# A change to a kernel

A Trainium2 kernel in raw Bass. Each change is traced through the code before it is run; then its result is given, and at the end why.

## The inputs

From the reference program:

~~~python
kernel_name = 'mk_decoder_preln_d1_seqx_r8_90e990'
~~~

The reference program's inputs, by name, type and shape:

~~~text
x: float32 [1, 1024, 128]
ctx_1024: float32 [1, 6404, 128]
L0_attn_down_w: float32 [128, 64]
L0_attn_down_b: float32 [64]
L0_attn_up_w: float32 [64, 128]
L0_attn_up_b: float32 [128]
L0_attn_norm1_w: float32 [64]
L0_attn_norm2_w: float32 [128]
L0_attn_qkv1_w: float32 [32, 96]
L0_attn_qkv1_b: float32 [96]
L0_attn_proj1_w: float32 [32, 32]
L0_attn_proj1_b: float32 [32]
L0_attn_rpb1: float32 [19, 8]
L0_attn_qkv2_w: float32 [32, 96]
L0_attn_qkv2_b: float32 [96]
L0_attn_proj2_w: float32 [32, 32]
L0_attn_proj2_b: float32 [32]
L0_attn_rpb2: float32 [39, 8]
L0_attn_ffn_w1: float32 [128, 256]
L0_attn_ffn_b1: float32 [256]
L0_attn_ffn_w2: float32 [256, 128]
L0_attn_ffn_b2: float32 [128]
L0_xattn_Wq: float32 [128, 128]
L0_ffn_router_w: float32 [128, 8]
L0_ffn_router_b: float32 [8]
L0_ffn_sw1: float32 [128, 256]
L0_ffn_sb1: float32 [256]
L0_ffn_sw2: float32 [256, 128]
L0_ffn_sb2: float32 [128]
L0_ffn_rw1: float32 [8, 128, 256]
L0_ffn_rb1: float32 [8, 256]
L0_ffn_rw2: float32 [8, 256, 128]
L0_ffn_rb2: float32 [8, 128]
~~~

## The kernel

This version passes the check below. Parts that the changes do not touch are left out, as marked.

~~~python
from contextlib import ExitStack
import concourse.bass as bass
from concourse import mybir
F32 = mybir.dt.float32
F32R = mybir.dt.float32r
BF16 = mybir.dt.bfloat16
I32 = mybir.dt.int32
U32 = mybir.dt.uint32
ALU = mybir.AluOpType
ACT = mybir.ActivationFunctionType
AX = mybir.AxisListType
P = 128
T = 1024
D = 128
NT = T // P
HALVES = 2
TH = NT // HALVES
CH = T // HALVES
# ... lines 19 to 21 left out
HID = 256
NC = HID // P
E = 8
EX = E + 1
TOP = 2
ST = TOP * 4 + E - 1
SG = 4
TW = HID + NC * D + NC
# ... lines 30 to 42 left out
PARTS = (slice(0, FRONT), slice(FRONT, NT))
# ... lines 44 to 51 left out
NV = V_EB1 + EX * NC
# ... lines 53 to 64 left out
L_STEPS = L_TILES + ST
# ... lines 66 to 71 left out
def decoder_layer(nc, x, xT, ctx, first, consts, proj_up, up_w, qkv_w, bias, late, moe_w1, moe_w2,
                  moe_b2, moe_tile, rows_dram, mix_dram, out):
    with ExitStack() as stack:
# ... lines 75 to 78 left out
        ps = stack.enter_context(nc.psum_tensor("ps", [P, 8, 512], F32))
        x_sb = sb("x_sb", [P, NT, D])
# ... lines 81 to 91 left out
        ffn_w2_sb = late_sb[:, L_FFN2:L_TILES].rearrange("p (c n) -> p c n", c=NC)
# ... lines 93 to 100 left out
        moe_w2_sb = sb("moe_w2_sb", [P, EX, NC, D])
# ... lines 102 to 106 left out
        minus_half = sb("minus_half", [P, NT])
# ... lines 108 to 110 left out
        st = sb("st", [P, NT, 6])
        mv = sb("mv", [P, NT, 2])
        rstd0 = sb("rstd0", [P, NT])
        xn = sb("xn", [P, NT, D])
        xs = sb("xs", [P, NT, D])
        xi = sb("xi", [P, NT, DI])
        xi2 = sb("xi2", [P, NT, DI])
        xi_sq = sb("xi_sq", [P, NT, DI + 1])
        ss = sb("ss", [P, NT])
        rstd1 = sb("rstd1", [P, NT])
# ... lines 121 to 133 left out
        ffn_hids = sb("ffn_hids", [P, 2, NC, CH])
        ffn_hid = [ffn_hids[:, h] for h in range(2)]
        bias_sb = ffn_hids[0:BIAS_ROWS].rearrange("p a c n -> p (a c n)")[:, 0:BIAS_COLS]
        hid = sb("hid", [P, DEEP, NC, CH])
# ... lines 138 to 145 left out
        v_sb = sb("v_sb", [P, NT, D])
        pr = sb("pr", [P, 2, T])
        prT = sb("prT", [P, 2, T])
        nmx = sb("nmx", [P, NT])
        den = sb("den", [P, NT])
        rden = sb("rden", [P, NT])
        xfT = [sb(f"xfT_{h}", [P, CH]) for h in range(2)]
        mv3 = sb("mv3", [P, NT, 2])
        rstd4 = sb("rstd4", [P, NT])
# ... lines 155 to 177 left out
        past = spare[:, 128:128 + ST * E].rearrange("p (j e) -> p j e", e=E)
        tile_f = sb("tile_f", [P, ST])
        tile_i = sb("tile_i", [P, ST], I32)
        free20 = prod[1][:].rearrange("p d n -> p (d n)")
        xg = free20[:, 0:ST * D].rearrange("p (j d) -> p j d", d=D)
        xgT = free20[:, ST * D:2 * ST * D]
        hid_s = xn[:].rearrange("p t d -> p (t d)")[:, 0:3 * NC * P].rearrange("p (a c n) -> p a c n", a=3, c=NC)
# ... lines 185 to 188 left out
        acc = sb("acc", [P, NT, D])
# ... lines 190 to 194 left out
        winT = [hid[0:C + 1].rearrange("p a c n -> p (a c n)")[:, 0:HALVES * XCOLS],
                prT[0:C + 1].rearrange("p a n -> p (a n)")[:, 0:HALVES * XCOLS]]
        w1_hi = sb("w1_hi", [P, EX, HID], F32R)
        w1_lo = sb("w1_lo", [P, EX, HID], F32R)
        with ExitStack() as early:
            hT, sq = [None] * HALVES, [None] * HALVES
            for h in range(HALVES):
                hT[h] = early.enter_context(nc.sbuf_tensor(f"hT_{h}", [P, CH], F32))
                sq[h] = early.enter_context(nc.sbuf_tensor(f"sq_{h}", [P, TH, D], F32))
        xf_hi, xf_lo = [None] * HALVES, [None] * HALVES
        for h in range(HALVES):
# ... lines 206 to 226 left out
        xf_high_ready = sem("xf_high_ready")
# ... lines 228 to 293 left out
        x2_ready = sem("x2_ready")
# ... lines 295 to 298 left out
        xfT_ready = sem("xfT_ready")
        lg_ps = sem("lg_ps")
        lg_ready = sem("lg_ready")
# ... lines 302 to 307 left out
        moe_h_ready = sem("moe_h_ready")
# ... lines 309 to 318 left out
        ld_sorted = [sem(f"ld_sorted_{g}") for g in range(-(-ST // SG))]
        ld_tile = [sem(f"ld_tile_{n}") for n in range(RING)]
        sorted_ps = sem("sorted_ps")
        sorted_ready = sem("sorted_ready")
        tile_h_ps = sem("tile_h_ps")
        tile_h_ready = sem("tile_h_ready")
        tile_ps = sem("tile_ps")
        tile_ready = sem("tile_ready")
# ... lines 327 to 355 left out
        GROUPS = [(a, min(a + SG, ST)) for a in range(0, ST, SG)]
# ... lines 357 to 360 left out
        LAST = (HALVES - 1, EX - 1)
# ... lines 362 to 370 left out
        def pT_parts(t):
            if t < 4:
                return [("act" if t % 2 else "dve", 0, t + 1)]
            return [("dve", 0, 4), ("act", 4, t + 1)]
# ... lines 375 to 380 left out
        def pT_count(t, engine):
            return sum(e == engine for u in range(t + 1) for e, _, _ in pT_parts(u))
# ... lines 383 to 396 left out
        def parts_before(t):
            return sum(len(pT_parts(u)) for u in range(t))
        @block.sync
        def _(sp):
# ... lines 401 to 414 left out
            def load_tile(j):
                sp.wait_ge(tiles_ready, 1)
                if j < RING:
                    sp.wait_ge(wv_ready[1], HD * HALVES)
                    sp.wait_ge(xc_tok_ps, HALVES)
# ... lines 420 to 426 left out
            def load_sorted():
                sp.wait_ge(scattered, 16 * TOP * TH)
                sp.wait_ge(wv_ps[1], HALVES)
                for g, (a, z) in enumerate(GROUPS):
                    sp.dma_start(xg[:, a:z, :], rows_v[:, a:z, :]).then_inc(ld_sorted[g], 16)
            def store_mix(g):
                a, z = GROUPS[g]
                sp.wait_ge(tile_ready, z)
                sp.dma_start(mix_v[:, a:z, :], xg[:, a:z, :]).then_inc(mix_stored, 16)
            sp.wait_ge(cleared, 5)
            sp.wait_ge(ld_moe, 32)
            sp.dma_start(rows_v, spread(zeros[:], 1, ST)).then_inc(rows_clear, 16)
# ... lines 439 to 443 left out
            for g in range(len(GROUPS)):
                for j in range(RING + g * SG, min(RING + (g + 1) * SG, ST)):
# ... lines 446 to 448 left out
            for h in range(HALVES):
# ... lines 450 to 455 left out
            sp.wait_ge(stored, 16 * NT)
        @block.gpsimd
        def _(pool):
# ... lines 459 to 476 left out
            def xs_begin():
# ... lines 478 to 480 left out
                step(pool.tensor_tensor(xs[:], x_sb[:], spread(rows_sb[:, R_B2:R_B2 + D], 1, NT), ALU.add))
            def xn_tiles():
                pool.wait_ge(rstd0_ready, 2)
                for t in range(NT):
# ... lines 485 to 500 left out
            def clear():
# ... lines 502 to 504 left out
                for h in range(HALVES):
# ... lines 506 to 523 left out
            def gather():
                pool.wait_ge(mix_stored, 16 * len(GROUPS))
                pool.wait_ge(wv_ps[0], HALVES)
# ... lines 527 to 586 left out
        def _(act):
# ... lines 588 to 677 left out
            def ffn_gelu(h, c):
                act.wait_ge(ffn_h_ps, h * NC + c + 1)
                act.activation(ffn_hid[h][:, c, :], ps[:, bank(h, c), :], ACT.Gelu,
# ... lines 681 to 693 left out
            def pT_copy(t):
                for n, (engine, a, z) in enumerate(pT_parts(t)):
                    if engine == "act":
# ... lines 697 to 699 left out
                        else:
                            act.wait_ge(qkv_ps[1], 2 * HALVES)
                        act.activation(prT[:, t % 2, a * P:z * P], ps[:, pT_bank(t, n), 0:(z - a) * P],
                                       ACT.Copy).then_inc(pT_act, 1)
            def xfT_copy(h, n):
# ... lines 705 to 707 left out
                act.activation(xfT[h][:, a * P:z * P], ps[:, at, k * P:(k + z - a) * P],
                               ACT.Copy).then_inc(xfT_ready, 1)
            def xf_high(h, n):
# ... lines 711 to 714 left out
                act.activation(xf_hi[h][:, a * P:z * P], ps[:, at, k * P:(k + z - a) * P],
                               ACT.Copy).then_inc(xf_high_ready, 1)
            def router_exp(h):
                act.wait_ge(lg_ready, h + 1)
                act.activation(lg[h][:], lg[h][:], ACT.Exp).then_inc(lexp_ready, 1)
            def wT_copy(h):
                act.wait_ge(wT_ps, h + 1)
                if h:
                    act.wait_ge(b2_ps, h)
                act.activation(wT[h][:], ps[0:EX, slot_bank(bias_slot(h)), :], ACT.Copy).then_inc(wT_ready, 1)
            def sorted_copy(g):
                a, z = GROUPS[g]
                act.wait_ge(sorted_ps, g + 1)
                act.wait_ge(wv_ps[1], HALVES)
                act.activation(xgT[:, a * P:z * P], ps[:, sorted_bank(g), 0:(z - a) * P],
                               ACT.Copy).then_inc(sorted_ready, 1)
            def tile_gelu(j):
                act.wait_ge(tile_h_ps, j + 1)
                act.wait_ge(xp_ready, HALVES)
# ... lines 734 to 740 stand in the diff
                act.wait_ge(moe_h_ps, k * NC + c + 1)
                if k >= DEEP:
                    act.wait_ge(moe_ps, k - DEEP + 1)
                else:
                    act.wait_ge(qkv_ps[0], HALVES)
                i = V_EB1 + e * NC + c
                act.activation(hid[:, k % DEEP, c, :], ps[:, c, :], ACT.Gelu,
                               bias=cols_sb[:, i:i + 1]).then_inc(moe_h_ready, 1)
            half_copy()
            downc_copy()
            wqc_copy()
            bias_split()
            window_cols(0, 0)
            window_cols(0, 1)
            window_cols(1, 1)
# ... lines 756 to 778 left out
            ot_copy(1, 1)
            softmax(0)
            ot_copy(0, 1)
            xc20_copy(1)
            softmax(1)
            pT_copy(1)
            softmax(2)
            xp_squares(1)
            softmax(3)
            pT_copy(3)
            hT_copy(1)
            ffn_gelu(1, 0)
            ffn_gelu(1, 1)
            xfT_copy(0, 0)
            xf_high(0, 0)
# ... lines 794 to 852 stand in the diff
        def _(dve):
            steps = [0]
            def step(ins):
                steps[0] += 1
                ins.then_inc(dve_step, 1)
            def settle():
                dve.wait_ge(dve_step, steps[0])
            def win_margins(b):
                a, z = BRANCHES[b]["first"]
                cut = BRANCHES[b]["windows"][0] * BRANCHES[b]["w"] - a
                dve.memset(winT[b][0:C, 0:a], 0.0)
                dve.memset(winT[b][0:C, a + cut:XCOLS + z + cut], 0.0)
                dve.memset(winT[b][0:C, XCOLS + z + T:2 * XCOLS], 0.0).then_inc(win_clear, 1)
                dve.memset(winT[b][C:C + 1, :], 1.0).then_inc(win_clear, 1)
            def mean_eps():
# ... lines 868 to 1002 left out
            def row_max(t):
                h = t // TH
                dve.wait_ge(s_ps, t + 1)
                step(dve.tensor_reduce(nmx[:, t:t + 1], score_cols(t), AX.X, ALU.max, negate=True))
                settle()
                dve.wait_ge(rstd3_ready, h + 1)
                dve.tensor_tensor(nmx[:, t:t + 1], nmx[:, t:t + 1], rstd3[h][:, t % TH:t % TH + 1],
                                  ALU.mult).then_inc(max_ready, 1)
            def pT_copy(t):
                for n, (engine, a, z) in enumerate(pT_parts(t)):
                    if engine == "dve":
# ... lines 1014 to 1016 left out
                        else:
                            dve.wait_ge(qkv_ps[1], 2 * HALVES)
                        dve.tensor_copy(prT[:, t % 2, a * P:z * P],
                                        ps[:, pT_bank(t, n), 0:(z - a) * P]).then_inc(pT_dve, 1)
            def x2_tile(t):
# ... lines 1022 to 1026 left out
                dve.scalar_tensor_tensor(x2[h][:, t % TH, :], value_cols(t), rden[:, t:t + 1],
                                         x1[h][:, t % TH, :], ALU.mult, ALU.add).then_inc(x2_ready, 1)
            def x2_moments(t):
                h = t // TH
                dve.wait_ge(x2_ready, t + 1)
                step(dve.bn_stats(st2[h][:, t % TH, :], x2[h][:, t % TH, :]))
                settle()
                dve.bn_aggr(mv3[:, t, :], st2[h][:, t % TH, :]).then_inc(stats3, 1)
# ... lines 1035 to 1040 left out
            def xf_low(h, n):
                a, z = XF_PARTS[n]
                dve.wait_ge(xf_high_ready, 2 * h + n + 1)
                dve.wait_ge(xfT_ready, 2 * h + n + 1)
                dve.tensor_tensor(xf_lo[h][:, a * P:z * P], xfT[h][:, a * P:z * P],
                                  xf_hi[h][:, a * P:z * P].bitcast(F32), ALU.subtract).then_inc(xf_low_ready, 1)
            def router_logits(h):
                dve.wait_ge(lg_ps, h + 1)
                logits = ps[:, bank(h, 3), 0:TH * E].rearrange("p (t e) -> p t e", t=TH)
                step(dve.tensor_tensor(lg[h][:], logits, spread(rows_sb[:, R_RB:R_RB + E], 1, TH), ALU.add))
                settle()
                step(dve.tensor_reduce(lmx[h][:], lg[h][:], AX.X, ALU.max))
                settle()
                dve.tensor_tensor(lg[h][:], lg[h][:], spread(lmx[h][:], 2, E), ALU.subtract).then_inc(lg_ready, 1)
            def router(h):
                dve.wait_ge(lexp_ready, h + 1)
                step(dve.tensor_reduce(lsum[h][:], lg[h][:], AX.X, ALU.add))
                settle()
                step(dve.reciprocal(lmx[h][:], lsum[h][:]))
                settle()
                step(dve.tensor_tensor(lg[h][:], lg[h][:], spread(lmx[h][:], 2, E), ALU.mult))
                settle()
                for op, dst in ((ALU.is_gt, gt[h]), (ALU.is_equal, eq[h])):
                    step(dve.tensor_tensor(dst[:].rearrange("p t (e f) -> p t e f", e=E), spread(lg[h][:], 2, E),
                                           spread(lg[h][:], 3, E), op))
                settle()
                step(dve.tensor_tensor(eq[h][:], eq[h][:], spread(tri_sb, 1, TH), ALU.mult))
                settle()
                step(dve.tensor_tensor(gt[h][:], gt[h][:], eq[h][:], ALU.add))
                settle()
                step(dve.tensor_reduce(eq[h][:, :, 0:E], gt[h][:].rearrange("p t (e f) -> p t e f", e=E), AX.X, ALU.add))
                settle()
                if h == 0:
                    dve.wait_ge(tri_ready, 2)
                    dve.tensor_scalar(chosen16[:, 0:TH, :], eq[h][:, :, 0:E], float(TOP), None,
                                      ALU.is_lt).then_inc(chosen_ready, 1)
                dve.scalar_tensor_tensor(wts[h][:, :, 1:EX], eq[h][:, :, 0:E], 2.0, lg[h][:], ALU.is_lt, ALU.mult)\
                   .then_inc(wts_ready, 1)
            def token_picks():
                for k in range(TOP):
                    step(dve.tensor_scalar(picks[:, k], eq[0][:, :, 0:E], float(k), None, ALU.is_equal))
                settle()
                step(dve.tensor_tensor(picked, picks[:], spread(lg[0][:], 1, TOP), ALU.mult))
                settle()
                step(dve.tensor_reduce(gates[:], picked, AX.X, ALU.add))
            def token_places():
                dve.wait_ge(counts_ps, 1)
                counts = ps[:, 3, 0:(TH + 1) * E].rearrange("p (t e) -> p t e", e=E)
                step(dve.tensor_tensor(over, spread(counts[:, TH, :], 2, 4), spread(steps_sb, 1, E), ALU.is_gt))
                settle()
                step(dve.tensor_reduce(size[:], over, AX.X, ALU.add))
                settle()
                step(dve.tensor_tensor(sizes, tri_sb.rearrange("p (e f) -> p e f", e=E), spread(size[:], 1, E), ALU.mult))
                settle()
                step(dve.tensor_reduce(begin[:], sizes, AX.X, ALU.add))
                settle()
                dve.scalar_tensor_tensor(place[:], spread(begin[:], 1, TH), float(P), counts[:, 0:TH, :], ALU.mult,
                                         ALU.add).then_inc(counts_taken, 1)
                dve.wait_ge(counts_taken, 1)
                step(dve.tensor_tensor(picked, picks[:], spread(place[:], 1, TOP), ALU.mult))
                settle()
                step(dve.tensor_reduce(place_f[:], picked, AX.X, ALU.add))
                settle()
                dve.tensor_copy(place_u[:], place_f[:]).then_inc(place_ready, 1)
            def tile_experts():
                step(dve.tensor_tensor(end[:], begin[:], size[:], ALU.add))
                settle()
                step(dve.tensor_tensor(past, spread(end[:], 1, ST), spread(tiles_sb, 2, E), ALU.is_le))
                settle()
                step(dve.tensor_reduce(tile_f[:], past, AX.X, ALU.add))
                settle()
                dve.tensor_scalar(tile_i[:], tile_f[:], float(E - 1), None, ALU.min).then_inc(tiles_ready, 1)
# ... lines 1113 to 1119 stand in the diff
                for t in range(TH):
                    step(dve.scalar_tensor_tensor(acc[:, t, :], mixed[:, 0, t, :], gates[:, 0, t:t + 1], acc[:, t, :],
                                                  ALU.mult, ALU.add))
                settle()
                for t in range(TH):
                    dve.scalar_tensor_tensor(acc[:, t, :], mixed[:, 1, t, :], gates[:, 1, t:t + 1], acc[:, t, :],
                                             ALU.mult, ALU.add).then_inc(mix_done, 1)
            def shared_add(h):
                dve.wait_ge(xf_ready, TH * (h + 1))
                dve.wait_ge(x2_ready, TH * (h + 1))
                dve.wait_ge(moe_ps, dense(h, 0) + 1)
                dve.tensor_tensor(x2[h], ps[:, slot_bank(slot(h, 0)), :].rearrange("p (t d) -> p t d", t=TH), x2[h],
                                  ALU.add).then_inc(moe_taken, TH)
            def bias_add(h):
                n = bias_slot(h)
                dve.wait_ge(b2_ps, h + 1)
                dve.wait_ge(moe_taken, n * TH)
                dve.tensor_tensor(x2[h], ps[:, slot_bank(n), :].rearrange("p (t d) -> p t d", t=TH), x2[h],
                                  ALU.add).then_inc(moe_taken, TH)
            def moe_add(h, e):
                n = slot(h, e)
                if e == 1:
                    dve.wait_ge(wts_ready, h + 1)
                dve.wait_ge(moe_taken, n * TH)
                if (h, e) != LAST:
                    dve.wait_ge(moe_ps, dense(h, e) + 1)
                for t in range(TH):
                    g = h * TH + t
                    if (h, e) == LAST:
                        dve.wait_ge(last_ps, t + 1)
                    dve.scalar_tensor_tensor(acc[:, g, :], output_cols(h, e, t), wts[h][:, t, e:e + 1],
                                             acc[:, g, :], ALU.mult, ALU.add).then_inc(moe_taken, 1)
# ... lines 1152 to 1215 left out
            row_max(0)
            row_max(1)
            pT_copy(0)
            xc_add(1)
            row_max(2)
            xp_add(1)
            x2_tile(0)
            row_max(3)
            pT_copy(2)
            x2_tile(1)
            x2_moments(0)
            xp_norm(1)
            x2_tile(2)
            x2_moments(1)
            x2_moments(2)
            x2_tile(3)
            x2_moments(3)
            x2_norm(0)
            x2_norm(1)
            x2_norm(2)
# ... lines 1236 to 1296 stand in the diff
        @block.tensor
        def _(pe):
            def mm(dst, lhs, rhs, start=True, stop=True):
                return pe.matmul(dst, lhs, rhs, start=start, stop=stop)
            def idle_columns(n):
                pe.wait_ge(cleared, 1)
                zeros = pu[0][:].rearrange("p i d -> p (i d)")
                for _ in range(n):
                    mm(ps[:, 6, :], zeros[:, 0:P], zeros)
            def centre():
                pe.wait_ge(ld_down, 16)
                mm(ps[:, 7, 0:DI], down_sb[:, DI:DI + P], down_sb[:, 0:DI]).then_inc(setup_ps, 1)
            def query_centre():
                pe.wait_ge(ld_down, 16)
                pe.wait_ge(ld_ctx, 16)
                pe.wait_ge(downc_ready, 1)
                mm(ps[:, 7, DI:DI + P], wqT_sb, down_sb[:, DI:DI + P]).then_inc(wqc_ps, 1)
            def xi_rows(n):
                pe.wait_ge(ld_xT[n], 16)
                pe.wait_ge(downc_ready, 1)
                for t in range(PARTS[n].start, PARTS[n].stop):
                    at = (t - PARTS[n].start) * DI
                    last = mm(ps[:, XI_BANK[n], at:at + DI], xT_sb[:, t * P:(t + 1) * P], downc[:])
                last.then_inc(xi_ps, 1)
            def keys(a):
# ... lines 1322 to 1324 left out
                last = mm(ps[:, 6 + a, :], wqT_sb, ctxT_sb[:, a * 512:(a + 1) * 512])
                if a == 1:
                    last.then_inc(k_ps, 1)
            def channels(b, n):
# ... lines 1329 to 1331 left out
                elif b == 0:
# ... lines 1333 to 1345 left out
            def qkv_rows(h):
# ... lines 1347 to 1352 left out
                for i in range(br["w"]):
                    for g in range(br["groups"]):
                        last = mm(ps[g * s:(g + 1) * s, 4 * h + 1, i * n:(i + 1) * n], cols[:, i, :],
                                  qkvw_sb[:, g * n:(g + 1) * n])
                last.then_inc(qkv_ps[0], 1)
            def qkv_columns(h, a):
                qkv_waits(1, h)
                at = h * XCOLS + 320 * a
                mm(ps[:, 4 * h + a, 0:320], qkvw_sb[:, QKV:QKV + P], winT[1][:, at:at + 320]).then_inc(qkv_ps[1], 1)
            def scores_side(a):
                pe.wait_ge(k_ready, 1)
                last = mm(ps[:, 6 + a, :], wqc, kT[:, a * 512:(a + 1) * 512])
                if a == 1:
                    last.then_inc(g_ps, 1)
            def proj_up():
# ... lines 1368 to 1370 left out
                for b in range(2):
                    mm(ps[:, 0, 128 * b:128 + 128 * b], projT_sb[:, b, :], up_sb[:, b, :])
                mm(ps[:, 0, 256:257], upb_sb[:], cols_sb[0:DI, V_PB:V_PB + 1]).then_inc(setup_ps, 1)
            def qk_sum(b, h, n):
# ... lines 1375 to 1384 left out
                for a in range(b + 1):
                    last = mm(banks[:, a, :], half_ident[:], src[:, 400 * a:400 * a + 400],
# ... lines 1387 to 1389 left out
                if n == 0:
                    pe.wait_ge(bias_ready, 1)
                    k = BIAS_ROWS if h == 0 else BIAS_MASK
                    for a in range(b + 1):
                        at = BIAS_AT[b] + 400 * a
                        mm(banks[:, a, :], bias_parts[0:k, BIAS_SEL + b * P:BIAS_SEL + (b + 1) * P],
                           bias_parts[0:k, at:at + 400], start=False, stop=False)
            def value_sum(b, h, part=0, parts=1):
# ... lines 1398 to 1408 left out
                for j in range(part * w // parts, (part + 1) * w // parts):
                    last = mm(dst, ident, src[:, :, j, :], start=(j == 0), stop=(j == w - 1))
                if part == parts - 1:
                    last.then_inc(wv_ps[b], 1)
            def v_rows():
                pe.wait_ge(g_ready, 1)
                for t in range(NT):
                    last = pe.transpose(ps[:, 6 + t // 4, (t % 4) * P:(t % 4 + 1) * P], kT[:, t * P:(t + 1) * P], ident)
                last.then_inc(v_ps, 1)
            def out_columns(b, h):
# ... lines 1419 to 1424 left out
                for c in range(br["chunks"]):
                    last = mm(ps[:, bank(h, 1 - b), c * s:(c + 1) * s],
                              ox[b][:, 4 * c:4 * c + 4, :].rearrange("p i c -> p (i c)"), fold_ap)
                last.then_inc(ot_ps[b], 1)
            def out_project(b, h):
# ... lines 1430 to 1435 left out
                for i in range(4):
                    cols = (n if i < 2 or br["w"] % 4 == 0 else n - 1) * s
                    last = mm(ps[:, at + i // 2, (i % 2) * 256:(i % 2) * 256 + cols], pu[b][:, i, :], ot[b][:, 0:cols])
# ... lines 1439 to 1451 left out
            def ffn_hidden(h, c):
                pe.wait_ge(hT_ready, h + 1)
                mm(ps[:, bank(h, c), :], ffn_w1_sb[:, c * P:(c + 1) * P], hT[h][:]).then_inc(ffn_h_ps, 1)
            def ffn_output(h):
                pe.wait_ge(xp_ready, h + 1)
                pe.wait_ge(ffn_h_ready, NC * (h + 1))
                for t in range(TH):
                    for c in range(NC):
                        last = mm(ps[:, bank(h, 2), t * D:(t + 1) * D], ffn_hid[h][:, c, t * P:(t + 1) * P],
                                  ffn_w2_sb[:, c, :], start=(c == 0), stop=(c == NC - 1))
# ... lines 1462 to 1467 left out
            def scores(t, a=0):
                h = t // TH
                if t % TH == 0:
                    pe.wait_ge(x1T_ready, h + 1)
                    pe.wait_ge(ffn_h_ready, NC * (h + 1))
# ... lines 1473 to 1477 left out
                elif t % TH >= 2:
                    pe.wait_ge(p_ready, t - 1)
                    if t > TH:
                        columns_copied(t - 2, 2)
# ... lines 1482 to 1486 left out
                last = mm(dst, q, gT[:, a * 512:a * 512 + n], stop=not diagonal)
                if diagonal:
                    last = mm(dst[:, n - P:n], ident16[:], causal16[:], start=False)
                    last.then_inc(s_ps, 1)
            def columns_copied(t, n):
                before = [e for u in range(t) for e, _, _ in pT_parts(u)] + [e for e, _, _ in pT_parts(t)[:n]]
                if before.count("act"):
                    pe.wait_ge(pT_act, before.count("act"))
                if before.count("dve"):
                    pe.wait_ge(pT_dve, before.count("dve"))
            def p_columns(t, n):
                pe.wait_ge(p_ready, t + 1)
                if t % TH == 0:
                    pe.wait_ge(x1_ready, t // TH + 1)
                columns_copied(t, n)
                _, a, z = pT_parts(t)[n]
                for k in range(a, z):
                    last = pe.transpose(ps[:, pT_bank(t, n), (k - a) * P:(k - a + 1) * P],
                                        pr[:, t % 2, key_at(t, k):key_at(t, k) + P], ident)
                last.then_inc(pT_ps, 1)
            def values(t):
                columns_copied(t, len(pT_parts(t)))
                if t == 0:
                    pe.wait_ge(v_ready, 1)
                if t % TH:
                    pe.wait_ge(x2_ready, t)
                for k in range(t + 1):
                    last = mm(value_cols(t), prT[:, t % 2, k * P:(k + 1) * P], v_sb[:, k, :],
                              start=(k == 0), stop=(k == t))
                last.then_inc(pv_ps, 1)
            def xf_columns(t):
# ... lines 1518 to 1520 left out
                elif t == TH:
                    columns_copied(NT - 1, 0)
                elif t % TH == TH - 1:
                    columns_copied(t, len(pT_parts(t)))
                at, n = xf_place(t)
                pe.transpose(ps[:, at, n * P:(n + 1) * P], xl[t // TH][:, t % TH, :], ident).then_inc(xfT_ps, 1)
            def router_logits(h):
                pe.wait_ge(xfT_ready, 2 * (h + 1))
                pe.wait_ge(ld_late, 16)
                for t in range(TH):
                    last = mm(ps[:, bank(h, 3), t * E:(t + 1) * E], xfT[h][:, t * P:(t + 1) * P], router_sb)
                last.then_inc(lg_ps, 1)
            def token_counts():
                pe.wait_ge(chosen_ready, 1)
                pe.wait_ge(tri_ready, 3)
                counts = ps[:, 3, 0:(TH + 1) * E]
                mm(counts, tri16[:], chosen16[:].rearrange("p t e -> p (t e)"), stop=False)
                for u in range(TH):
                    last = mm(counts[:, (u + 1) * E:].rearrange("p (t e) -> p t e", e=E), ones16[:],
                              spread(chosen16[:, u, :], 1, TH - u), start=False, stop=(u == TH - 1))
                last.then_inc(counts_ps, 1)
            def sorted_columns(g):
                a, z = GROUPS[g]
                pe.wait_ge(ld_sorted[g], 16)
                if g < 2:
                    pe.wait_ge(moe_taken, (g + 1) * TH)
                else:
                    pe.wait_ge(sorted_ready, g - 1)
                for j in range(a, z):
                    last = pe.transpose(ps[:, sorted_bank(g), (j - a) * P:(j - a + 1) * P], xg[:, j, :], ident)
                last.then_inc(sorted_ps, 1)
# ... lines 1552 to 1577 stand in the diff
            def weight_rows(h):
                n = bias_slot(h)
                pe.wait_ge(wts_ready, h + 1)
                if h == 0:
                    pe.wait_ge(counts_taken, 1)
                else:
                    pe.wait_ge(moe_taken, (n - 1) * TH)
                for t in range(TH):
                    last = pe.transpose(ps[0:EX, slot_bank(n), t * P:(t + 1) * P], wts[h][:, t, :], ident)
                last.then_inc(wT_ps, 1)
            def expert_bias(h):
                pe.wait_ge(wT_ready, h + 1)
                pe.wait_ge(ld_moe, 32)
                for t in range(TH):
                    last = mm(ps[:, slot_bank(bias_slot(h)), t * D:(t + 1) * D], wT[h][:, t * P:(t + 1) * P],
                              moe_b2_sb[:])
                last.then_inc(b2_ps, 1)
            def hidden(h, e, c):
                k = dense(h, e)
                if e == 0:
                    pe.wait_ge(xf_high_ready, 2 * (h + 1))
                    pe.wait_ge(xfT_ready, 2 * (h + 1))
                if k == 0:
                    pe.wait_ge(w1_low_ready, W1_CUTS)
# ... lines 1602 to 1607 stand in the diff
                if e == 0:
                    pe.wait_ge(xf_low_ready, 2 * (h + 1))
                mm(ps[:, c, :], w1_hi[:, e, cols], xf_lo[h][:], start=False).then_inc(moe_h_ps, 1)
            def output(h, e):
                k, n = dense(h, e), slot(h, e)
                pe.wait_ge(moe_h_ready, NC * (k + 1))
                if n == 0:
                    pe.wait_ge(xfT_ready, 2)
                    pe.wait_ge(ld_moe, 32)
                elif (h, e) == LAST:
                    pe.wait_ge(x2_ready, NT)
# ... lines 1619 to 1629 stand in the diff
                                  moe_w2_sb[:, e, c, :], start=(c == 0), stop=(c == NC - 1))
                    if (h, e) == LAST:
                        last.then_inc(last_ps, 1)
                    elif t == TH - 1:
                        last.then_inc(moe_ps, 1)
            idle_columns(1)
            idle_columns(1)
            idle_columns(1)
            centre()
            idle_columns(1)
            xi_rows(0)
            xi_rows(1)
            idle_columns(1)
            idle_columns(1)
            query_centre()
            idle_columns(1)
# ... lines 1646 to 1693 left out
            p_columns(0, 0)
            out_project(0, 1)
            scores(2)
            p_columns(1, 0)
            to_tokens(1)
            values(0)
            scores(3)
            p_columns(2, 0)
            values(1)
            p_columns(3, 0)
            values(2)
            h_columns(1)
            values(3)
            ffn_hidden(1, 0)
            xf_columns(0)
            ffn_hidden(1, 1)
            xf_columns(1)
            xf_columns(2)
            xf_columns(3)
            ffn_output(1)
            hidden(0, 0, 0)
# ... lines 1715 to 1810 stand in the diff
    import numpy as np
    import concourse.bacc as bacc
    from concourse.bass_utils import run_bass_kernel_spmd
    a = {n: np.asarray(v) for n, v in inputs.items()}
    f = np.float32
    def attn(name):
        return a["L0_attn_" + name]
    def moe(name):
        return a["L0_ffn_" + name]
    def grouped(n, groups):
        w = np.concatenate([attn(f"qkv{n}_w"), attn(f"qkv{n}_b")[None]], 0)
        return w.reshape(C + 1, 3, groups, -1, HD).transpose(0, 2, 1, 4, 3).reshape(C + 1, QKV)
    bias = np.zeros((BIAS_ROWS, BIAS_COLS), f)
    for b, (n, br) in enumerate(zip((1, 2), BRANCHES)):
        w, g, nh = br["w"], br["groups"], br["nh"]
# ... lines 1826 to 1837 left out
    cols[:, V_B1:V_B1 + NC] = attn("ffn_b1").reshape(NC, P).T
# ... lines 1839 to 1842 left out
    cols[:, V_EB1:] = b1.reshape(EX * NC, P).T
# ... lines 1844 to 1849 left out
    arrays = {
        "x": a["x"][0].reshape(NT, P, D).transpose(1, 0, 2),
# ... lines 1852 to 1861 left out
        "late": np.concatenate([fold, causal, moe("router_w"), tri, attn("ffn_w1"),
                                attn("ffn_w2").reshape(NC, P, D).transpose(1, 0, 2).reshape(P, -1),
                                np.tile(np.arange(ST, dtype=f), (P, 1)), np.tile(np.arange(4, dtype=f) * P, (P, 1))], 1),
        "moe_w1": np.concatenate([moe("sw1")[None], moe("rw1")], 0).transpose(1, 0, 2),
        "moe_w2": w2.reshape(EX, NC, P, D).transpose(2, 0, 1, 3),
        "moe_tile": np.concatenate([moe("rw1"), moe("rw2").reshape(E, NC, P, D).transpose(0, 2, 1, 3).reshape(E, P, -1),
                                    moe("rb1").reshape(E, NC, P).transpose(0, 2, 1)], 2),
# ... lines 1869 to 1874 left out
    rows_dram = nc.dram_tensor("rows_dram", (ST * P, D), F32, kind="Internal").ap()
    mix_dram = nc.dram_tensor("mix_dram", (ST * P, D), F32, kind="Internal").ap()
# ... lines 1877 to 1879 left out
~~~

## The check

Each version is built for the chip and then run in the instruction-level simulator with its race detector on. The run must end, and the outputs must be finite and agree with the reference within bounds. A version can fail by a data race, a semaphore race, a deadlock, NaN or inf, wrong values, a read of memory that it has not written, or a refusal by the build. The simulator fills memory that was never written with NaN and refuses most reads of bytes that still belong to an earlier tile.

## Change 1, to the kernel above

~~~diff
--- before.py
+++ after.py
@@ -734,7 +734,7 @@
                 if j >= 3:
                     act.wait_ge(tile_ps, j - 2)
                 for c in range(NC):
-                    act.activation(hid_s[:, j % 3, c, :], ps[:, 4 + j % 2, c * P:(c + 1) * P], ACT.Gelu,
+                    act.activation(hid_s[:, j % 3, c, :], ps[:, j % 2, c * P:(c + 1) * P], ACT.Gelu,
                                    bias=tile_w[j % RING][:, HID + NC * D + c:HID + NC * D + c + 1]).then_inc(tile_h_ready, 1)
             def moe_gelu(h, e, c):
                 k = dense(h, e)
@@ -794,59 +794,59 @@
             xfT_copy(0, 1)
             xf_high(0, 1)
             moe_gelu(0, 0, 0)
+            router_exp(0)
             moe_gelu(0, 0, 1)
-            router_exp(0)
             x1T_copy(1)
             softmax(4)
             softmax(5)
             pT_copy(4)
             softmax(6)
             pT_copy(5)
+            wT_copy(0)
             softmax(7)
-            wT_copy(0)
             pT_copy(6)
+            sorted_copy(0)
+            sorted_copy(1)
+            sorted_copy(2)
+            sorted_copy(3)
             pT_copy(7)
+            tile_gelu(0)
+            tile_gelu(1)
+            tile_gelu(2)
+            tile_gelu(3)
+            tile_gelu(4)
+            tile_gelu(5)
             xfT_copy(1, 0)
             xfT_copy(1, 1)
             xf_high(1, 0)
             xf_high(1, 1)
-            sorted_copy(0)
-            sorted_copy(1)
+            tile_gelu(6)
+            tile_gelu(7)
+            tile_gelu(8)
+            tile_gelu(9)
+            tile_gelu(10)
+            tile_gelu(11)
+            tile_gelu(12)
+            tile_gelu(13)
+            tile_gelu(14)
             router_exp(1)
-            sorted_copy(2)
-            sorted_copy(3)
             moe_gelu(1, 0, 0)
             moe_gelu(1, 0, 1)
             moe_gelu(1, 1, 0)
-            tile_gelu(0)
             moe_gelu(1, 1, 1)
-            tile_gelu(1)
-            tile_gelu(2)
             moe_gelu(1, 2, 0)
-            tile_gelu(3)
             moe_gelu(1, 2, 1)
-            tile_gelu(4)
             moe_gelu(1, 3, 0)
-            tile_gelu(5)
             moe_gelu(1, 3, 1)
-            tile_gelu(6)
+            moe_gelu(1, 4, 0)
+            moe_gelu(1, 4, 1)
             wT_copy(1)
-            moe_gelu(1, 4, 0)
-            tile_gelu(7)
-            moe_gelu(1, 4, 1)
-            tile_gelu(8)
             moe_gelu(1, 5, 0)
-            tile_gelu(9)
             moe_gelu(1, 5, 1)
-            tile_gelu(10)
             moe_gelu(1, 6, 0)
-            tile_gelu(11)
             moe_gelu(1, 6, 1)
-            tile_gelu(12)
             moe_gelu(1, 7, 0)
-            tile_gelu(13)
             moe_gelu(1, 7, 1)
-            tile_gelu(14)
             moe_gelu(1, 8, 0)
             moe_gelu(1, 8, 1)
         @block.vector
@@ -1113,7 +1113,7 @@
             def tile_copy(j):
                 dve.wait_ge(tile_ps, j + 1)
                 dve.wait_ge(sorted_ps, j // SG + 1)
-                dve.tensor_copy(xg[:, j, :], ps[:, 6 + j % 2, 0:D]).then_inc(tile_ready, 1)
+                dve.tensor_copy(xg[:, j, :], ps[:, 2 + j % 2, 0:D]).then_inc(tile_ready, 1)
             def mix():
                 dve.wait_ge(mix_back, 16 * TOP * TH)
                 dve.wait_ge(moe_taken, 2 * TH)
@@ -1236,61 +1236,61 @@
             x2_norm(3)
             xf_low(0, 0)
             xf_low(0, 1)
+            router_logits(0)
             x1_moments(1)
-            router_logits(0)
+            router(0)
+            token_picks()
             row_max(4)
+            token_places()
             row_max(5)
-            router(0)
             pT_copy(4)
-            token_picks()
+            tile_experts()
+            row_max(6)
             pT_copy(5)
             x2_tile(4)
-            token_places()
-            row_max(6)
+            x2_moments(4)
             shared_add(0)
-            x2_moments(4)
-            tile_experts()
             x2_tile(5)
             x2_moments(5)
+            row_max(7)
             pT_copy(6)
-            row_max(7)
+            bias_add(0)
             x2_norm(4)
             x2_tile(6)
             x2_moments(6)
             pT_copy(7)
-            bias_add(0)
             x2_norm(5)
             x2_norm(6)
             x2_tile(7)
             x2_moments(7)
+            tile_copy(0)
+            tile_copy(1)
             x2_norm(7)
+            tile_copy(2)
+            tile_copy(3)
             xf_low(1, 0)
             xf_low(1, 1)
             router_logits(1)
-            tile_copy(0)
-            shared_add(1)
-            router(1)
-            tile_copy(1)
-            tile_copy(2)
-            moe_add(1, 1)
-            tile_copy(3)
             tile_copy(4)
-            moe_add(1, 2)
             tile_copy(5)
             tile_copy(6)
+            tile_copy(7)
+            tile_copy(8)
+            tile_copy(9)
+            tile_copy(10)
+            tile_copy(11)
+            tile_copy(12)
+            tile_copy(13)
+            tile_copy(14)
+            router(1)
+            shared_add(1)
+            moe_add(1, 1)
+            moe_add(1, 2)
             bias_add(1)
             moe_add(1, 3)
-            tile_copy(7)
-            tile_copy(8)
             moe_add(1, 4)
-            tile_copy(9)
-            tile_copy(10)
             moe_add(1, 5)
-            tile_copy(11)
-            tile_copy(12)
             moe_add(1, 6)
-            tile_copy(13)
-            tile_copy(14)
             mix()
             moe_add(1, 7)
             moe_add(1, 8)
@@ -1552,26 +1552,22 @@
             def tile_hidden(j):
                 pe.wait_ge(sorted_ready, j // SG + 1)
                 pe.wait_ge(ld_tile[j % RING], 16 * (j // RING + 1))
-                if j == 0:
-                    pe.wait_ge(xfT_ready, 2 * HALVES)
-                    pe.wait_ge(xf_high_ready, 2 * HALVES)
-                elif j == 1:
-                    columns_copied(NT - 1, len(pT_parts(NT - 1)))
+                if j < 2:
+                    pe.wait_ge(moe_h_ready, NC)
                 else:
                     pe.wait_ge(tile_h_ready, NC * (j - 1))
                 w1 = tile_w[j % RING]
                 for c in range(NC):
-                    last = mm(ps[:, 4 + j % 2, c * P:(c + 1) * P], w1[:, c * P:(c + 1) * P], xgT[:, j * P:(j + 1) * P])
+                    last = mm(ps[:, j % 2, c * P:(c + 1) * P], w1[:, c * P:(c + 1) * P], xgT[:, j * P:(j + 1) * P])
                 last.then_inc(tile_h_ps, 1)
             def tile_output(j):
                 pe.wait_ge(tile_h_ready, NC * (j + 1))
-                if j == 1:
-                    pe.wait_ge(lg_ready, HALVES)
-                    pe.wait_ge(x2_ready, NT)
-                elif j >= 2:
+                if j < 2:
+                    pe.wait_ge(sorted_ready, len(GROUPS))
+                else:
                     pe.wait_ge(tile_ready, j - 1)
                 for c in range(NC):
-                    last = mm(ps[:, 6 + j % 2, 0:D], hid_s[:, j % 3, c, :],
+                    last = mm(ps[:, 2 + j % 2, 0:D], hid_s[:, j % 3, c, :],
                               tile_w[j % RING][:, HID + c * D:HID + (c + 1) * D],
                               start=(c == 0), stop=(c == NC - 1))
                 last.then_inc(tile_ps, 1)
@@ -1602,6 +1598,8 @@
                     pe.wait_ge(p_ready, TH)
                 else:
                     pe.wait_ge(moe_h_ready, NC * (k - 1) + c + 1)
+                    if k == 1:
+                        pe.wait_ge(tile_h_ready, NC * ST)
                 cols = slice(c * P, (c + 1) * P)
                 mm(ps[:, c, :], w1_hi[:, e, cols], xf_hi[h][:], stop=False)
                 mm(ps[:, c, :], w1_lo[:, e, cols], xf_hi[h][:], start=False, stop=False)
@@ -1619,11 +1617,10 @@
                     pe.wait_ge(wts_ready, HALVES)
                     pe.wait_ge(xfT_ready, 2 * HALVES)
                     pe.wait_ge(xf_high_ready, 2 * HALVES)
-                    pe.wait_ge(tile_h_ready, NC * ST)
-                    pe.wait_ge(tile_ready, ST)
                 else:
                     pe.wait_ge(moe_taken, TH * (n - 1))
-                    pe.wait_ge(sorted_ready, len(GROUPS))
+                    if n < 4:
+                        pe.wait_ge(tile_ready, ST)
                 for t in range(TH):
                     for c in range(NC):
                         last = mm(output_cols(h, e, t), hid[:, k % DEEP, c, t * P:(t + 1) * P],
@@ -1715,96 +1712,96 @@
             router_logits(0)
             hidden(0, 0, 1)
             x1_columns(1)
+            output(0, 0)
             scores(4, 0)
             scores(4, 1)
-            output(0, 0)
+            token_counts()
             scores(5, 0)
             scores(5, 1)
             p_columns(4, 0)
             p_columns(4, 1)
-            token_counts()
             values(4)
-            p_columns(5, 0)
             scores(6, 0)
             scores(6, 1)
+            p_columns(5, 0)
             p_columns(5, 1)
+            weight_rows(0)
             values(5)
-            weight_rows(0)
-            p_columns(6, 0)
             scores(7, 0)
             scores(7, 1)
+            p_columns(6, 0)
             p_columns(6, 1)
             expert_bias(0)
+            sorted_columns(0)
             values(6)
             p_columns(7, 0)
             p_columns(7, 1)
+            sorted_columns(1)
+            sorted_columns(2)
             values(7)
+            sorted_columns(3)
+            tile_hidden(0)
+            tile_hidden(1)
+            tile_hidden(2)
+            tile_output(0)
+            tile_hidden(3)
+            tile_output(1)
+            tile_hidden(4)
+            tile_output(2)
             xf_columns(4)
             xf_columns(5)
             xf_columns(6)
             xf_columns(7)
-            sorted_columns(0)
-            sorted_columns(1)
+            tile_hidden(5)
+            tile_output(3)
+            tile_hidden(6)
+            tile_output(4)
             router_logits(1)
+            tile_hidden(7)
+            tile_output(5)
+            tile_hidden(8)
+            tile_output(6)
+            tile_hidden(9)
+            tile_output(7)
+            tile_hidden(10)
+            tile_output(8)
+            tile_hidden(11)
+            tile_output(9)
+            tile_hidden(12)
+            tile_output(10)
+            tile_hidden(13)
+            tile_output(11)
+            tile_hidden(14)
+            tile_output(12)
+            tile_output(13)
+            tile_output(14)
             hidden(1, 0, 0)
             hidden(1, 0, 1)
-            sorted_columns(2)
-            sorted_columns(3)
             hidden(1, 1, 0)
-            tile_hidden(0)
             hidden(1, 1, 1)
-            tile_hidden(1)
-            tile_hidden(2)
-            tile_output(0)
             output(1, 0)
             hidden(1, 2, 0)
-            tile_hidden(3)
-            tile_output(1)
             hidden(1, 2, 1)
-            tile_hidden(4)
-            tile_output(2)
             output(1, 1)
             hidden(1, 3, 0)
-            tile_hidden(5)
-            tile_output(3)
             hidden(1, 3, 1)
-            tile_hidden(6)
-            tile_output(4)
             output(1, 2)
+            hidden(1, 4, 0)
+            hidden(1, 4, 1)
             weight_rows(1)
-            hidden(1, 4, 0)
-            tile_hidden(7)
-            tile_output(5)
-            hidden(1, 4, 1)
-            tile_hidden(8)
-            tile_output(6)
-            expert_bias(1)
             output(1, 3)
             hidden(1, 5, 0)
-            tile_hidden(9)
-            tile_output(7)
             hidden(1, 5, 1)
-            tile_hidden(10)
-            tile_output(8)
+            expert_bias(1)
             output(1, 4)
             hidden(1, 6, 0)
-            tile_hidden(11)
-            tile_output(9)
             hidden(1, 6, 1)
-            tile_hidden(12)
-            tile_output(10)
             output(1, 5)
             hidden(1, 7, 0)
-            tile_hidden(13)
-            tile_output(11)
             hidden(1, 7, 1)
-            tile_hidden(14)
-            tile_output(12)
             output(1, 6)
             hidden(1, 8, 0)
-            tile_output(13)
             hidden(1, 8, 1)
-            tile_output(14)
             output(1, 7)
             output(1, 8)
 def kernel(**inputs):
~~~

### Trace

**Step 1, the hunks in order.**
- `tile_gelu` reads PSUM bank `j % 2` instead of `4 + j % 2`; it writes `hid_s`.
- The ACT call list changes. `router_exp(0)` and `wT_copy(0)` move up, all four `sorted_copy` go before `pT_copy(7)`, and all `tile_gelu` go before `moe_gelu(1, ...)`.
- `tile_copy` reads bank `2 + j % 2` instead of `6 + j % 2`; it writes `xg`.
- The DVE call list changes. Router work moves earlier, and the tile copies come before `router(1)`.
- `tile_hidden` and `tile_output` use banks 0/1 and 2/3 and have new first waits on `moe_h_ready` and `sorted_ready`.
- `hidden` gains a wait on `tile_h_ready` at `k == 1`.
- `output` loses two waits for LAST and gains `tile_ready` for `n < 4` in place of `sorted_ready`.
- The PE call list changes. `output(0, 0)`, `token_counts`, `weight_rows(0)`, `scores(6..7)` and the `sorted_columns` move, and tiles run as one block.

**Step 2, constants.** `ST = TOP * 4 + E - 1` gives 15. `GROUPS` is (0,4), (4,8), (8,12), (12,15), four groups. `NC` is 2, `TH` is 4, `NT` is 8. `pT_parts(t)` for t of 4 to 7 is a DVE part for key blocks 0 to 4 and an ACT part for 4 to t+1.

**Step 3, can the early router moves hang?** PE issues `router_logits(0)` before `hidden(0, 0, 1)`. DVE reaches `router_logits(0)` after `xf_low(0, 1)` and raises `lg_ready`. ACT runs `router_exp(0)` on `lg_ready` 1 before `moe_gelu(0, 0, 1)`, so nothing on that path needs the later gelu. `output(0, 0)` waits for `moe_h_ready` 2, which those gelus supply; neither needs `scores(4)`. DVE `router(0)` raises `chosen_ready`, then `row_max(4)` needs `scores(4)`, whose visible waits are `x1T_ready` and `ffn_h_ready`. `token_places` waits `counts_ps`, and PE has `token_counts` directly after `scores(4, 1)` and before `scores(5)`. This part advances.

**Step 4, tokens 5 to 7.** `scores(6)` needs `p_ready` 5 and `columns_copied(4, 2)`. DVE `pT_copy(4)` precedes `row_max(6)`, and ACT `pT_copy(4)` follows `softmax(5)`. `p_columns(5, ...)` comes after `scores(6)`, while DVE takes `row_max(6)` before `pT_copy(5)`, which matches. `weight_rows(0)` waits `counts_taken` 1, already raised. ACT `wT_copy(0)` stands before `softmax(7)`; its `wT_ps` comes from PE before `scores(7)`, so it does not depend on token 7. `scores(7)` needs `p_ready` 6 and `columns_copied(5, 2)`, both supplied. `row_max(7)` precedes DVE `pT_copy(6)`, and PE likewise issues `scores(7)` before `p_columns(6, ...)`. The order fits.

**Step 5, sorted groups 0 and 1.** `sorted_columns(0)` waits `ld_sorted[0]` and `moe_taken` 4. The latter is `shared_add(0)`, which DVE reaches after `x2_moments(4)`; its `moe_ps` comes from `output(0, 0)`. The loads hang on the scatter, whose pool lines are partly left out. `sorted_columns(1)` waits `moe_taken` 8, raised by `bias_add(0)`. That needs `b2_ps` 1 from `expert_bias(0)`, earlier on PE, and sits after DVE `pT_copy(6)`, whose columns are also earlier on PE. No cycle here.

**Step 6, sorted groups 2 and 3 against token 7.** The PE list reads: `p_columns(7, 1)`, `sorted_columns(1)`, `sorted_columns(2)`, `values(7)`, `sorted_columns(3)`. The ACT list reads: `pT_copy(6)`, `sorted_copy(0)` to `sorted_copy(3)`, `pT_copy(7)`. Does `values(7)` need something that ACT does only after the fourth copy?

`values(t)` begins with `columns_copied(t, len(pT_parts(t)))`. For t = 7 the list holds ACT entries for tokens 1, 3, 4, 5, 6 and, from `pT_parts(7)[:2]`, token 7. The wait is `pT_act >= 6`. ACT has given 5 by the end of `pT_copy(6)`. The sixth increment is in `pT_copy(7)`.

Before `pT_copy(7)` ACT meets `sorted_copy(3)`, which does `act.wait_ge(sorted_ps, g + 1)`, thus 4. `sorted_ps` rises by one per `sorted_columns`, on its last transpose. By `values(7)` PE has issued groups 0, 1 and 2, so it stands at 3. The fourth comes from `sorted_columns(3)`, behind `values(7)` on the same PE stream.

**Step 7, can either queue get past?** The waits are in each engine's own instruction stream. The Trainium skill's page on TensorE says that only LDWEIGHTS is pulled ahead and that matmuls stay in program order; its queue description gives ACT as strict FIFO. A transpose of group 3 cannot overtake the blocked wait of `values(7)`, nor the ACT copy of token 7 the wait in `sorted_copy(3)`. Besides its load, `sorted_columns(2)` itself only needs `sorted_ready` 1, so once the loads are in PE does reach `values(7)`. The old order had `sorted_copy(0)` after `pT_copy(7)` and had no such loop. The cycle is closed: PE waits for `pT_act` 6, ACT waits for `sorted_ps` 4.

**Step 8, the rest, briefly.** `tile_hidden(0)` writes bank 0 after `moe_h_ready` 2, which covers the last gelu reads of banks 0 and 1 by `moe_gelu(0, 0, c)`. Whether scores or sorted columns lie in those banks depends on `sorted_bank` and the score placement, which are left out. `tile_output(0)` waits `sorted_ready` 4, which covers all sorted reads. `hidden` at k = 1 waits `tile_h_ready` 30, but k = 1 comes after `hidden(1, 0, c)` at the counts that `dense` would give, and `dense` is left out; PE order already puts `tile_output(14)`, with its wait for `tile_h_ready` 30, before both. LAST keeps `wts_ready` and `xf_high_ready`, and tile reads were waited for by earlier outputs. None of these is reached in full, since all tile work follows step 6.

**Step 9, weighing.** The loop between `values(7)` and `sorted_copy(3)` is fixed by printed lines and occurs on every schedule. A race in the earlier part is possible, for instance through unseen bank maps. The forecast is that the run stops with PE and ACT waiting on each other.

Verdict before the run: it deadlocks (chance of passing: 2 in 100).

### Result

The version deadlocked.

~~~text
DeadlockException: Deadlock detected!
simulate(): machine quiescent with 10 timeline(s) still parked — deadlock:
  Core 0: PE waits for ACT, ACT waits for PE.
  Core 0: PE is stuck at I-2034 (EventSemaphore, just before kernel.py:1300): pT_act (Sem201) is 5 and must be >= 6. ACT I-706 (Activation, kernel.py:702) would add 1, but comes 3 instructions after I-702, where ACT is stuck.
  Core 0: ACT is stuck at I-702 (EventSemaphore, just before kernel.py:729): sorted_ps (Sem237) is 3 and must be >= 4. PE I-2047 (Matmult, kernel.py:1550) would add 1, but comes 12 instructions after I-2034, where PE is stuck.
  Core 0: DVE is stuck at I-1283 (TensorScalarPtr, kernel.py:1027): pv_ps (Sem203) is 7 and must be >= 8. PE I-2042 (Matmult, kernel.py:1300) would add 1, but comes 8 instructions after I-2034, where PE is stuck.
  Core 0: SP is stuck at I-145 (TensorLoad, kernel.py:422): tile_ps (Sem241) is 0 and must be >= 1. PE I-2066 (Matmult, kernel.py:1300) would add 1, but comes 24 instructions after I-2034, where PE is stuck; 14 more instructions would add to it.
  Core 0: PL is stuck at I-485 (TensorScalarPtr, kernel.py:471): stats3 (Sem205) is 7 and must be >= 8. DVE I-1287 (BNStatsAggregate, kernel.py:1034) wo
~~~

## Trying a fix

Steps 6 and 7 found this: PE's pT_act 5 against 6 is the wait in values(7), and ACT's sorted_ps 3 against 4 is the wait in sorted_copy(3). ACT must copy token 7 before group 3; the DVE, SP and PL waits follow.

~~~diff
--- before.py
+++ after.py
@@ -809,6 +809,6 @@
             sorted_copy(1)
             sorted_copy(2)
+            pT_copy(7)
             sorted_copy(3)
-            pT_copy(7)
             tile_gelu(0)
             tile_gelu(1)
~~~

ACT needs only p_columns(7, 1) for the sixth pT_act, so values(7) and then sorted_columns(3) can run. No count changes. The printed tile order also advances: tile_gelu(5) needs tile_hidden(5), whose tile_h_ready 8 comes from tile_gelu(3), and xf_columns(7) finds x2_norm(7) ahead of tile_copy(2). The risk is a race that the deadlock hid, in bank maps or pool lines left out; it looks small. Chance of passing: 86 in 100.

The patched version passed the check.

The run confirms that the loop is gone and that no later fault shows in the simulator; the patched version was not run on a chip. The patch cures the fault, giving up one copy's lead over `pT_copy(7)`. "ACT must copy token 7 before group 3" is too strong: `sorted_columns(3)` ahead of `values(7)` is another place, untested. "ACT needs only p_columns(7, 1)" is false: `sorted_copy(2)` first needs `sorted_ps` 3.

## Why change 1 failed

The deciding rule is in the code and message: waits stand in each engine's own instruction stream, and a wait whose increment stands behind a wait on its own outcome is never met. The TensorE page says matmuls stay in order and ACT is strict FIFO, and the hang page names unsatisfiable waits, so a chip would hang too (not run). Before the change, `pT_copy(7)` stood ahead of all four sorted copies.

The trace in hindsight. The forecast was right, by the true cause, and step 6 decided it. Recounting `pT_parts`, the group waits and the call lists bears it out. One side remark in step 8 is wrong: it puts k = 1 after `hidden(1, 0, c)`. `moe_gelu(1, 0, 0)` waits for `moe_h_ps` at `k * NC + c + 1`, and `hidden(1, 0, 0)` gives the third increment, so k = 1 is `hidden(1, 0, c)` itself. The verdict does not rest on it. Step 7 holds: PE reaches `values(7)`.

Step 5 left the scatter open; the result settles it, since `sorted_ps` reached 3. The advance claimed in steps 3 and 4 is confirmed, as PE got to `values(7)`. Step 8 rested on the left-out `dense` and `sorted_bank`; the failing run never got to tile work, and the patched version's pass speaks for those waits in the simulator only.

To carry over. When instructions with waits are moved ahead of another instruction on one engine, check for each moved wait whether its producer stands behind a wait that needs, directly or through further engines, the instruction that was passed; here the fourth group stood behind `values(7)`, the first three did not.
